# A change to a kernel

A Trainium2 kernel in Tile for eight cores. Each change is traced through the code before it is run; then its result is given, and at the end why.

## The inputs

From the reference program:

~~~python
kernel_name = 'mk_conv_seq_d2_conv_nhwc96_6575f0'
~~~

The reference program's inputs, by name, type and shape, before any split over the cores:

~~~text
x: bfloat16 [4, 128, 96, 96]
L0_conv_g_w: bfloat16 [64, 128]
L0_conv_g_b: bfloat16 [64]
L0_conv_theta_w: bfloat16 [64, 128]
L0_conv_theta_b: bfloat16 [64]
L0_conv_phi_w: bfloat16 [64, 128]
L0_conv_phi_b: bfloat16 [64]
L0_conv_W_w: bfloat16 [128, 64]
L0_conv_W_b: bfloat16 [128]
L0_conv_bn_gamma: bfloat16 [128]
L0_conv_bn_beta: bfloat16 [128]
L0_conv_bn_mean: bfloat16 [128]
L0_conv_bn_var: bfloat16 [128]
L1_conv_g_w: bfloat16 [64, 128]
L1_conv_g_b: bfloat16 [64]
L1_conv_theta_w: bfloat16 [64, 128]
L1_conv_theta_b: bfloat16 [64]
L1_conv_phi_w: bfloat16 [64, 128]
L1_conv_phi_b: bfloat16 [64]
L1_conv_W_w: bfloat16 [128, 64]
L1_conv_W_b: bfloat16 [128]
L1_conv_bn_gamma: bfloat16 [128]
L1_conv_bn_beta: bfloat16 [128]
L1_conv_bn_mean: bfloat16 [128]
L1_conv_bn_var: bfloat16 [128]
~~~

## The kernel

This version passes the check below. Lines that stand in the diff are not repeated here, as marked.

~~~python
import concourse.bass as bass
import concourse.tile as tile
from concourse import mybir
from concourse.libnrt import (
    PhysicalAddress,
    get_dma_mask_from_physical,
    logical_to_physical_core_id,
)
from concourse.masks import make_identity
BF16 = mybir.dt.bfloat16
F32 = mybir.dt.float32
# ... lines 12 to 45 stand in the diff
        xmid = [xs, x2]
        ov = cp.tile([C, 8, HQ], BF16, name="ov")
# ... lines 48 to 203 stand in the diff
                    nid = arm.node_id_4 & 1
                    phys = [logical_to_physical_core_id(base + q, nid, trn_type="TRN2") for q in range(8)]
# ... lines 206 to 328 stand in the diff
~~~

## The check

Each version is built for the chip and then run in the instruction-level simulator with its race detector on. The run must end, and the outputs must be finite and agree with the reference within bounds. A version can fail by a data race, a semaphore race, a deadlock, NaN or inf, wrong values, a read of memory that it has not written, or a refusal by the build. The simulator fills memory that was never written with NaN and refuses most reads of bytes that still belong to an earlier tile. Tile gives a tile its slot at its first write; tiles of one tag take their slots in the order in which the code first writes them, while other ready work may be reordered; a deadlock over slots is found when the kernel is built.

## Change 1, to the kernel above

~~~diff
--- before.py
+++ after.py
@@ -12,34 +12,77 @@
 ALU = mybir.AluOpType
 AX = mybir.AxisListType
 ACTF = mybir.ActivationFunctionType
-PSUM = bass.MemoryType.PSUM
+ENG = mybir.EngineType
 C, CI, H, W = 128, 64, 96, 96
 HQ = 48 * 96
-NCH = 9
-CH = 512
 SHIFT = 32.0
 GW = 66
-PIECES = [(256, [0, 1, 2]), (128, [3, 4]), (256, [5, 6, 7, 8])]
-PIECE_W = [w + len(t) * GW for w, t in PIECES]
-PAIR_COL = {"a": (0, 0), "bc": (0, 128), "de": (1, 0), "fg": (2, 0), "hi": (2, 128)}
-PAIR_TILES = {"a": (0, 0), "bc": (1, 2), "de": (3, 4), "fg": (5, 6), "hi": (7, 8)}
-ORDER = [("bc", 0), ("de", 0), ("fg", 0), ("hi", 0), ("a", 2), ("bc", 1), ("de", 1), ("fg", 1), ("hi", 1)]
-ORDER1 = [("bc", 0), ("de", 0), ("bc", 1), ("a", 2), ("de", 1), ("fg", 0), ("hi", 0), ("fg", 1), ("hi", 1)]
+PIECES = [[0, 1, 2], [3, 4], [5, 6, 7, 8]]
+PIECE_OF = {t: k for k, ts in enumerate(PIECES) for t in ts}
+PIECE_W = [len(t) * (128 + GW) for t in PIECES]
+HALF = [0, 0, 1, 0, 1, 0, 1, 0, 1]
+CHUNKS = [[(512 * c, 512) for c in range(9)], [(512 * c, 512) for c in range(8)] + [(4096, 256), (4352, 256)]]
 def input_shard_spec():
     return {}
+def half_of(side, t):
+    return 1 if (side == 1 and t == 0) else HALF[t]
+def make_groups():
+    seq = []
+    def add(l, ch, side, tiles):
+        seq.extend([(l, ch, side, t)] for t in tiles)
+    a_pair = lambda l, ch: seq.extend([[(l, ch, 0, 0)], [(l, ch, 1, 0)]])
+    L = 0
+    for pr in ((1, 2), (3, 4), (5, 6), (7, 8)):
+        for ch in (0, 1):
+            add(L, ch, 0, pr)
+    for ch in (0, 1):
+        a_pair(L, ch)
+    for pr in ((1, 2), (3, 4), (5, 6), (7, 8)):
+        for ch in (0, 1):
+            add(L, ch, 1, pr)
+    for ch in range(2, 9):
+        add(L, ch, 0, range(1, 9))
+        a_pair(L, ch)
+        add(L, ch, 1, range(1, 9))
+    L = 1
+    for ch in (0, 1):
+        add(L, ch, 0, range(1, 5))
+        a_pair(L, ch)
+        add(L, ch, 1, range(1, 5))
+    for ch in (0, 1):
+        add(L, ch, 0, range(5, 9))
+    for ch in (0, 1):
+        add(L, ch, 1, range(5, 9))
+    for ch in range(2, 8):
+        add(L, ch, 0, range(1, 9))
+        a_pair(L, ch)
+        add(L, ch, 1, range(1, 9))
+    groups = [seq[0:1]]
+    i, n = 1, 3
+    while i < len(seq):
+        groups.append(seq[i:i + n])
+        i += n
+        n = 5 - n
+    for ch in (8, 9):
+        lo = [(L, ch, 0, t) for t in (0, 1, 3, 5, 7)] + [(L, ch, 1, t) for t in (1, 3, 5, 7)]
+        hi = [(L, ch, 1, t) for t in (0, 2, 4, 6, 8)] + [(L, ch, 0, t) for t in (2, 4, 6, 8)]
+        bl = [lo[j:j + 2] for j in range(0, 9, 2)]
+        bh = [hi[j:j + 2] for j in range(0, 9, 2)]
+        banks = [b for p in zip(bl, bh) for b in p]
+        groups += [banks[0:3], banks[3:5], banks[5:8], banks[8:10]]
+    return groups
 def kernel(tc, ins, outs):
     nc = tc.nc
     out = outs[0]
     x_in = ins["x"]
-    pid = nc.sync.partition_id()
-    groups = [list(range(8))]
+    all8 = [list(range(8))]
     with (
         tc.sbuf_pool(name="const", bufs=1) as cp,
         tc.sbuf_pool(name="work", bufs=2) as wp,
-        tc.sbuf_pool(name="pp", bufs=4) as pp,
-        tc.psum_pool(name="ps_s", bufs=2) as ps_s,
+        tc.sbuf_pool(name="pp", bufs=7) as pp,
+        tc.psum_pool(name="ps_s", bufs=1) as ps_s,
         tc.psum_pool(name="ps_acc", bufs=1) as ps_acc,
-        tc.psum_pool(name="ps_m", bufs=2) as ps_m,
+        tc.psum_pool(name="ps_m", bufs=1) as ps_m,
     ):
         xs = cp.tile([C, HQ], BF16, name="xs")
         x2 = cp.tile([C, HQ], BF16, name="x2")
@@ -48,156 +91,181 @@
         th = [cp.tile([128, HQ], BF16, name=f"th{l}") for l in range(2)]
         own = [[cp.tile([128, PIECE_W[k]], BF16, name=f"own{l}_{k}") for k in range(3)] for l in range(2)]
         rcv = [[cp.tile([128, PIECE_W[k]], BF16, name=f"rcv{l}_{k}") for k in range(3)] for l in range(2)]
-        phc = [[[cp.tile([128, PIECES[k][0]], BF16, name=f"phc{l}_{s}_{k}") for k in range(3)] for s in range(2)] for l in range(2)]
-        rcps = cp.tile([128, 2, NCH, 4], F32, name="rcps")
+        rca = [cp.tile([128, 128], BF16, name=f"rca{l}") for l in range(2)]
+        phc = [[[cp.tile([128, len(PIECES[k]) * 128], BF16, name=f"phc{l}_{s}_{k}") for k in range(3)] for s in range(2)] for l in range(2)]
+        rcps = cp.tile([128, 2, 10, 4], F32, name="rcps")
         negc = cp.tile([128, 1], F32, name="negc")
+        warm = cp.tile([128, 1], F32, name="warm")
         ident = cp.tile([128, 128], BF16, name="ident")
-        nc.vector.memset(negc[:], -SHIFT)
-        nc.gpsimd.memset(ov[:, 1:8, :].rearrange("p a b -> p (a b)").bitcast(F32), 0.0)
-        warm = cp.tile([128, 1], F32, name="warm")
-        epst = cp.tile([128, 1], F32, name="epst")
-        nc.vector.memset(epst[:], 1e-5)
-        b_idx = pid // 2
-        h_idx = pid % 2
-        for k in range(3):
-            src = x_in[bass.ds(b_idx, 1), :, bass.ds(h_idx * 48 + 16 * k, 16), :].rearrange("b c h w -> c (b h w)")
-            nc.sync.dma_start(out=xs[:, k * 1536:(k + 1) * 1536], in_=src)
-        make_identity(nc, ident[:])
+        dupid = cp.tile([64, 2, 64], BF16, name="dupid")
+        mhalf = cp.tile([128, 2], F32, name="mhalf")
+        veps = cp.tile([128, 2], F32, name="veps")
+        rstd = cp.tile([128, 2], F32, name="rstd")
+        mean = [cp.tile([128, 1], F32, name=f"mean{l}") for l in range(2)]
         prm = []
         for l in range(2):
+            prm.append({
+                "tp": cp.tile([128, 128], BF16, name=f"tp{l}"),
+                "gw": cp.tile([64, 128], BF16, name=f"gw{l}"),
+                "tb": cp.tile([128, 1], BF16, name=f"tb{l}"),
+                "ww": cp.tile([128, 64], BF16, name=f"ww{l}"),
+                "gb": cp.tile([64, 1], BF16, name=f"gb{l}"),
+                "bn": cp.tile([128, 5], BF16, name=f"bn{l}"),
+                "wt": cp.tile([128, 320], BF16, name=f"wt{l}"),
+                "tbf": cp.tile([128, 1], F32, name=f"tbf{l}"),
+                "inv": cp.tile([128, 1], F32, name=f"inv{l}"),
+                "wsc": cp.tile([128, 64], BF16, name=f"wsc{l}"),
+                "wT": cp.tile([64, 128], BF16, name=f"wT{l}"),
+                "dlt": cp.tile([128, 1], F32, name=f"dlt{l}"),
+                "beff": cp.tile([128, 1], F32, name=f"beff{l}"),
+            })
+        def wload(eng, l):
             g = lambda n: ins[f"L{l}_conv_{n}"][:]
-            d = {}
-            eng = nc.scalar if l == 0 else nc.gpsimd
-            d["tp"] = cp.tile([128, 128], BF16, name=f"tp{l}")
-            eng.dma_start(out=d["tp"][0:64, :], in_=g("theta_w"))
-            eng.dma_start(out=d["tp"][64:128, :], in_=g("phi_w"))
-            d["gw"] = cp.tile([64, 128], BF16, name=f"gw{l}")
-            eng.dma_start(out=d["gw"][:], in_=g("g_w"))
-            d["tb"] = cp.tile([128, 1], BF16, name=f"tb{l}")
-            eng.dma_start(out=d["tb"][0:64, :], in_=g("theta_b")[:, None])
-            eng.dma_start(out=d["tb"][64:128, :], in_=g("theta_b")[:, None])
-            d["ww"] = cp.tile([128, 64], BF16, name=f"ww{l}")
-            nc.gpsimd.dma_start(out=d["ww"][:], in_=g("W_w"))
-            d["gb"] = cp.tile([64, 1], BF16, name=f"gb{l}")
-            nc.gpsimd.dma_start(out=d["gb"][:], in_=g("g_b")[:, None])
-            d["bn"] = cp.tile([128, 5], BF16, name=f"bn{l}")
+            eng.dma_start(out=prm[l]["tp"][0:64, :], in_=g("theta_w"))
+            eng.dma_start(out=prm[l]["tp"][64:128, :], in_=g("phi_w"))
+            eng.dma_start(out=prm[l]["gw"][:], in_=g("g_w"))
+        def bload(eng, l):
+            g = lambda n: ins[f"L{l}_conv_{n}"][:]
+            for h in range(2):
+                eng.dma_start(out=prm[l]["tb"][h * 64:(h + 1) * 64, :], in_=g("theta_b")[:, None])
+        def eload(eng, l):
+            g = lambda n: ins[f"L{l}_conv_{n}"][:]
+            eng.dma_start(out=prm[l]["ww"][:], in_=g("W_w"))
+            eng.dma_start(out=prm[l]["gb"][:], in_=g("g_b")[:, None])
             for j, nm in enumerate(["W_b", "bn_gamma", "bn_beta", "bn_mean", "bn_var"]):
-                nc.gpsimd.dma_start(out=d["bn"][:, j:j + 1], in_=g(nm)[:, None])
-            prm.append(d)
+                eng.dma_start(out=prm[l]["bn"][:, j:j + 1], in_=g(nm)[:, None])
+        make_identity(nc, ident[:])
+        wload(nc.scalar, 0)
+        with tc.manual_schedule(engines={ENG.SP}):
+            for k in range(3):
+                for arm in tc.SwitchCoreId([ENG.SP], n=128):
+                    r = arm.logical % 8
+                    src = x_in[r // 2, :, (r % 2) * 48 + 16 * k:(r % 2) * 48 + 16 * k + 16, :].rearrange("c h w -> c (h w)")
+                    nc.sync.dma_start(out=xs[:, k * 1536:(k + 1) * 1536], in_=src)
+                if k == 0:
+                    bload(nc.sync, 0)
+            eload(nc.sync, 0)
+            wload(nc.sync, 1)
+            bload(nc.sync, 1)
+            eload(nc.sync, 1)
+        nc.vector.memset(negc[:], -SHIFT)
+        nc.vector.memset(rcps[:], 1.0)
         for l in range(2):
             for k in range(3):
-                nc.gpsimd.memset(own[l][k][:, PIECES[k][0]:], 1.0)
-        wts = []
+                nc.gpsimd.memset(own[l][k][:, len(PIECES[k]) * 128:], 1.0)
+        nc.gpsimd.memset(mhalf[:], -0.5)
+        def m_tile(shape, dt, name):
+            return ps_m.tile(shape, dt, name=name, tag="m")
         def prep_weights(l):
             d = prm[l]
-            r = {}
-            pt = ps_m.tile([128, 128], BF16, name="pt", tag="m")
-            nc.tensor.transpose(pt[:], d["tp"][:], ident[:])
-            r["thT"] = cp.tile([128, 2, 64], BF16, name=f"thT{l}")
-            r["pg"] = [cp.tile([128, 128], BF16, name=f"pg{l}_{hh}") for hh in range(2)]
-            for hh in range(2):
-                nc.vector.tensor_copy(r["pg"][hh][:, hh * 64:hh * 64 + 64], pt[:, 64:128])
-            for j in range(2):
-                nc.vector.tensor_copy(r["thT"][:, j, :], pt[:, 0:64])
-            pg = ps_m.tile([128, 64], BF16, name="pg", tag="m")
-            nc.tensor.transpose(pg[:], d["gw"][:], ident[0:64, 0:64])
-            for hh in range(2):
-                nc.vector.tensor_copy(r["pg"][hh][:, 64 - hh * 64:128 - hh * 64], pg[:])
-            r["tbf"] = cp.tile([128, 1], F32, name=f"tbf{l}")
-            nc.vector.tensor_copy(r["tbf"][:], d["tb"][:])
-            wts.append(r)
+            pt = m_tile([128, 192], BF16, "pt")
+            nc.tensor.transpose(pt[:, 0:128], d["tp"][:], ident[:])
+            nc.tensor.transpose(pt[:, 128:192], d["gw"][:], ident[0:64, 0:64])
+            nc.vector.tensor_copy(d["wt"][:, 0:128], pt[:, 64:192])
+            nc.vector.tensor_copy(d["wt"][:, 192:256], pt[:, 0:64])
+            nc.vector.tensor_copy(d["wt"][:, 256:320], pt[:, 0:64])
+            nc.vector.tensor_copy(d["wt"][:, 128:192], pt[:, 64:128])
+            nc.vector.tensor_copy(d["tbf"][:], d["tb"][:])
+        def prep_rstd():
+            for l in range(2):
+                nc.vector.tensor_scalar(out=veps[:, l:l + 1], in0=prm[l]["bn"][:, 4:5], scalar1=1e-5, scalar2=None, op0=ALU.add)
+            nc.gpsimd.tensor_tensor(out=rstd[:], in0=veps[:], in1=mhalf[:], op=ALU.pow)
         def prep_bn(l):
-            d, r = prm[l], wts[l]
+            d = prm[l]
             bn = d["bn"]
-            sq = cp.tile([128, 1], F32, name=f"sq{l}")
-            nc.scalar.activation(sq[:], bn[:, 4:5], ACTF.Sqrt, bias=epst[:], scale=1.0)
-            inv = cp.tile([128, 1], F32, name=f"inv{l}")
-            nc.vector.reciprocal(inv[:], sq[:])
-            nc.vector.tensor_mul(inv[:], inv[:], bn[:, 1:2])
-            wsc = cp.tile([128, 64], BF16, name=f"wsc{l}")
-            nc.vector.tensor_scalar(out=wsc[:], in0=d["ww"][:], scalar1=inv[:, 0:1], scalar2=None, op0=ALU.mult)
-            pw = ps_m.tile([64, 128], BF16, name="pw", tag="m")
-            nc.tensor.transpose(pw[:], wsc[:], ident[:])
-            r["wT"] = cp.tile([64, 128], BF16, name=f"wT{l}")
-            nc.vector.tensor_copy(r["wT"][:], pw[:])
-            pb = ps_m.tile([128, 1], F32, name="pb", tag="m")
-            nc.tensor.matmul(pb[:], lhsT=r["wT"][:], rhs=d["gb"][:], start=True, stop=True)
-            dlt = cp.tile([128, 1], F32, name=f"dlt{l}")
-            nc.vector.tensor_sub(dlt[:], bn[:, 0:1], bn[:, 3:4])
-            beff = cp.tile([128, 1], F32, name=f"beff{l}")
-            nc.vector.scalar_tensor_tensor(out=beff[:], in0=dlt[:], scalar=inv[:, 0:1], in1=bn[:, 2:3], op0=ALU.mult, op1=ALU.add)
-            nc.vector.tensor_add(beff[:], beff[:], pb[:])
-            r["beff"] = beff
+            nc.vector.tensor_mul(d["inv"][:], rstd[:, l:l + 1], bn[:, 1:2])
+            nc.vector.tensor_scalar(out=d["wsc"][:], in0=d["ww"][:], scalar1=d["inv"][:, 0:1], scalar2=None, op0=ALU.mult)
+            nc.vector.tensor_sub(d["dlt"][:], bn[:, 0:1], bn[:, 3:4])
+            nc.vector.scalar_tensor_tensor(out=d["beff"][:], in0=d["dlt"][:], scalar=d["inv"][:, 0:1], in1=bn[:, 2:3], op0=ALU.mult, op1=ALU.add)
+            pw = m_tile([64, 128], BF16, "pw")
+            nc.tensor.transpose(pw[:], d["wsc"][:], ident[:])
+            nc.vector.tensor_copy(d["wT"][:], pw[:])
+        def prep_bn2(l):
+            d = prm[l]
+            pb = m_tile([128, 1], F32, "pb")
+            nc.tensor.matmul(pb[:], lhsT=d["wT"][:], rhs=d["gb"][:], start=True, stop=True)
+            nc.vector.tensor_add(d["beff"][:], d["beff"][:], pb[:])
+        def theta_mm(l, ch, ps):
+            nc.tensor.matmul(ps, lhsT=prm[l]["wt"][:, 192:320], rhs=xmid[l][:, ch * 512:(ch + 1) * 512], start=True, stop=True)
         def theta(l, ch):
-            pth = ps_m.tile([128, CH], F32, name="pth", tag="m")
-            nc.tensor.matmul(pth[:], lhsT=wts[l]["thT"][:].rearrange("p a b -> p (a b)"), rhs=xmid[l][:, ch * CH:(ch + 1) * CH], start=True, stop=True)
-            nc.vector.tensor_scalar(out=th[l][:, ch * CH:(ch + 1) * CH], in0=pth[:], scalar1=wts[l]["tbf"][:, 0:1], scalar2=None, op0=ALU.add)
-        def xtile(l, t):
+            pth = m_tile([128, 512], F32, "pth")
+            theta_mm(l, ch, pth[:])
+            nc.vector.tensor_scalar(out=th[l][:, ch * 512:(ch + 1) * 512], in0=pth[:], scalar1=prm[l]["tbf"][:, 0:1], scalar2=None, op0=ALU.add)
+        def pcol(t):
+            k = PIECE_OF[t]
+            return k, PIECES[k].index(t)
+        def conv(l, t, ps):
             rb, cg = divmod(t, 3)
-            return xmid[l][:].rearrange("c (h w) -> c h w", w=W)[:, rb * 16:(rb + 1) * 16, cg * 32:(cg + 1) * 32]
-        mean = [None, None]
-        def kv(l, k):
-            pairs = [p for p in ("a", "bc", "de", "fg", "hi") if PAIR_COL[p][0] == k]
-            gts = []
-            for pair in pairs:
-                t0, t1 = PAIR_TILES[pair]
-                col = PAIR_COL[pair][1]
-                for hh, t in enumerate((t0, t1)):
-                    pph = ps_m.tile([128, CH], F32, name="pph", tag="m")
-                    nc.tensor.matmul(pph[:], lhsT=wts[l]["pg"][hh][:], rhs=xtile(l, t), start=True, stop=True)
-                    tmp = wp.tile([128, 128], BF16, name="tmp", tag="tmp", bufs=6)
-                    nc.vector.tensor_reduce(
-                        out=tmp[:].rearrange("p (r j) -> p r j", j=16),
-                        in_=pph[:].rearrange("p (r a j b) -> p r j a b", a=2, b=2, j=16),
-                        axis=AX.XY, op=ALU.max)
-                    hs = slice(hh * 64, hh * 64 + 64)
-                    gs = slice(64 - hh * 64, 128 - hh * 64)
-                    nc.vector.tensor_copy(own[l][k][hs, col:col + 128], tmp[hs, :])
-                    if not (pair == "a" and hh == 1):
-                        gts.append((t, tmp, gs))
-                if pair == "a":
-                    m = cp.tile([128, 1], F32, name=f"mean{l}")
-                    nc.vector.tensor_reduce(out=m[:], in_=own[l][k][:, col:col + 128], axis=AX.X, op=ALU.add)
-                    nc.vector.tensor_scalar(out=m[:], in0=m[:], scalar1=1.0 / 128, scalar2=None, op0=ALU.mult)
-                    mean[l] = m
-                nc.vector.tensor_scalar(out=phc[l][0][k][:, col:col + 128], in0=own[l][k][:, col:col + 128], scalar1=mean[l][:, 0:1], scalar2=None, op0=ALU.subtract)
-            nt = len(PIECES[k][1])
-            pgt = ps_m.tile([128, nt, 64], F32, name="pgt", tag="m")
-            for t, tmp, gs in gts:
-                nc.tensor.matmul(pgt[:, PIECES[k][1].index(t), :], lhsT=tmp[:], rhs=ident[:, gs], start=True, stop=True)
-            off = PIECES[k][0]
+            xt = xmid[l][:].rearrange("c (h w) -> c h w", w=W)[:, rb * 16:(rb + 1) * 16, cg * 32:(cg + 1) * 32]
+            nc.tensor.matmul(ps, lhsT=prm[l]["wt"][:, HALF[t] * 64:HALF[t] * 64 + 128], rhs=xt, start=True, stop=True)
+            k, j = pcol(t)
+            nc.vector.tensor_reduce(
+                out=own[l][k][:, j * 128:(j + 1) * 128].rearrange("p (r j) -> p r j", j=16),
+                in_=ps.rearrange("p (r a j b) -> p r j a b", a=2, b=2, j=16),
+                axis=AX.XY, op=ALU.max)
+            if t == 0:
+                mb = cp.tile([64, 1], F32, name=f"mb{l}")
+                mbb = cp.tile([64, 1], BF16, name=f"mbb{l}")
+                nc.vector.tensor_reduce(out=mb[:], in_=own[l][0][0:64, 0:128], axis=AX.X, op=ALU.add)
+                nc.vector.tensor_copy(mbb[:], mb[:])
+                return mbb
+        def mean_dup(l, mbb):
+            pm = m_tile([128, 1], F32, "pm")
+            nc.tensor.matmul(pm[:], lhsT=dupid[:].rearrange("p a b -> p (a b)"), rhs=mbb[:], start=True, stop=True)
+            nc.vector.tensor_copy(mean[l][:], pm[:])
+        def center(l, t0, t1):
+            k, j0 = pcol(t0)
+            _, j1 = pcol(t1)
+            sl = slice(j0 * 128, (j1 + 1) * 128)
+            nc.vector.tensor_scalar(out=phc[l][0][k][:, sl], in0=own[l][k][:, sl], scalar1=mean[l][:, 0:1], scalar2=None, op0=ALU.subtract)
+        def g_transpose(l, k):
+            nt = len(PIECES[k])
+            pgt = m_tile([128, nt, 64], F32, "pgt")
+            for j, t in enumerate(PIECES[k]):
+                gs = slice(64 - HALF[t] * 64, 128 - HALF[t] * 64)
+                nc.tensor.matmul(pgt[:, j, :], lhsT=own[l][k][:, j * 128:(j + 1) * 128], rhs=ident[:, gs], start=True, stop=True)
+            off = nt * 128
             gv = own[l][k][:, off:off + nt * GW].rearrange("p (n e) -> p n e", e=GW)
             nc.vector.tensor_copy(gv[:, :, 0:64], pgt[:])
         def gsl(l, side, t):
-            k = next(k for k in range(3) if t in PIECES[k][1])
-            off = PIECES[k][0] + PIECES[k][1].index(t) * GW
-            src = own if side == 0 else rcv
-            return src[l][k][:, off:off + 65]
-        def phl(l, side, pair, half):
-            k, col = PAIR_COL[pair]
-            return phc[l][side][k][half * 64:(half + 1) * 64, col:col + 128]
-        def step_tiles(l, st):
-            pair, side = st
-            if side == 2:
-                return [(0, 0), (1, 0)], [phl(l, 0, "a", 0), phl(l, 1, "a", 1)]
-            return [(side, t) for t in PAIR_TILES[pair]], [phl(l, side, pair, 0), phl(l, side, pair, 1)]
-        cc = tc.collective(replica_groups=groups, shared_outs=[r[:] for rr in rcv for r in rr] + [ov[:]], sems=15)
-        with cc as cc:
+            k, j = pcol(t)
+            off = len(PIECES[k]) * 128 + j * GW
+            return (own if side == 0 else rcv)[l][k][:, off:off + 65]
+        def phl(l, side, t):
+            k, j = pcol(t)
+            h = half_of(side, t)
+            return phc[l][side][k][h * 64:(h + 1) * 64, j * 128:(j + 1) * 128]
+        shared = [r[:] for rr in rcv for r in rr] + [r[:] for r in rca] + [ov[:]]
+        with tc.collective(replica_groups=all8, shared_outs=shared, sems=16) as cc:
+            def pair_mask(ps):
+                return get_dma_mask_from_physical(ps, ps ^ 1)
+            pair_bits = bin(get_dma_mask_from_physical(0, 1)).count("1")
             def exchange(l, k):
                 sem = cc.sems[l * 3 + k]
-                for arm in tc.SwitchCoreId([mybir.EngineType.Pool], n=128):
+                for arm in tc.SwitchCoreId([ENG.Pool], n=128):
                     ps = arm.pa.phys
                     pa = PhysicalAddress.from_phys(ps ^ 1)
-                    cc.remote_dma(rcv[l][k][:], own[l][k][:], remote_sem=sem, pid=pa.pnc, routing_id=pa.rid,
-                                  dma_engine_mask=get_dma_mask_from_physical(ps, ps ^ 1))
-                cc.wait_inc(sem, bin(get_dma_mask_from_physical(0, 1)).count("1"), acquire=[rcv[l][k][:]])
-            def center_rcv(l, k):
-                w = PIECES[k][0]
-                nc.vector.tensor_scalar(out=phc[l][1][k][:], in0=rcv[l][k][:, 0:w], scalar1=mean[l][:, 0:1], scalar2=None, op0=ALU.subtract)
+                    kw = dict(remote_sem=sem, pid=pa.pnc, routing_id=pa.rid, dma_engine_mask=pair_mask(ps))
+                    cc.remote_dma(rcv[l][k][:], own[l][k][:], **kw)
+                    if k == 0:
+                        cc.remote_dma(rca[l][64:128, :], own[l][0][0:64, 0:128], **kw)
+            def receive(l, k):
+                sem = cc.sems[l * 3 + k]
+                acq = [rcv[l][k][:]] + ([rca[l][64:128, :]] if k == 0 else [])
+                cc.wait_inc(sem, pair_bits * len(acq), acquire=acq)
+                nt = len(PIECES[k])
+                m = mean[l]
+                if k == 0:
+                    nc.vector.tensor_scalar(out=phc[l][1][0][64:128, 0:128], in0=rca[l][64:128, :], scalar1=m[64:128, 0:1], scalar2=None, op0=ALU.subtract)
+                c0 = 128 if k == 0 else 0
+                nc.vector.tensor_scalar(out=phc[l][1][k][:, c0:nt * 128], in0=rcv[l][k][:, c0:nt * 128], scalar1=m[:, 0:1], scalar2=None, op0=ALU.subtract)
             def send_out(ch):
                 sem = cc.sems[6 + ch]
-                sl = slice(ch * CH, (ch + 1) * CH)
-                for arm in tc.SwitchCoreId([mybir.EngineType.Pool], n=256):
+                q0, qn = CHUNKS[1][ch]
+                sl = slice(q0, q0 + qn)
+                dst = out.rearrange("b c (t h) w -> c b t (h w)", t=2)
+                src = ov[:].rearrange("p (b t) q -> p b t q", t=2)
+                for arm in tc.SwitchCoreId([ENG.Pool, ENG.SP], n=256):
                     lg = arm.logical
                     base = lg - lg % 8
                     r = lg % 8
@@ -206,123 +274,228 @@
                     if r == 0:
                         tot = sum(bin(get_dma_mask_from_physical(phys[q], phys[0])).count("1") for q in range(1, 8))
                         cc.wait_inc(sem, tot, acquire=[ov[:, 1:8, sl]])
+                        for t in range(2):
+                            nc.sync.dma_start(out=dst[:, :, t, sl], in_=src[:, :, t, sl])
                     else:
                         pa = PhysicalAddress.from_phys(phys[0])
                         cc.remote_dma(ov[:, r, sl], ov[:, 0, sl], remote_sem=sem, pid=pa.pnc, routing_id=pa.rid,
                                       dma_engine_mask=get_dma_mask_from_physical(phys[r], phys[0]))
-                dst = out.rearrange("b c (t h) w -> c b t (h w)", t=2)
-                src = ov[:].rearrange("p (b t) q -> p b t q", t=2)
-                for t in range(2):
-                    nc.sync.dma_start(out=dst[:, :, t, sl], in_=src[:, :, t, sl])
-            state = {}
+            groups = make_groups()
+            n = len(groups)
+            s_ps, p_sb = {}, {}
+            received = set()
+            total = {}
+            for g in groups:
+                for b in g:
+                    for v in b:
+                        total[v[:2]] = total.get(v[:2], 0) + 1
+            def ensure(i):
+                if i >= n:
+                    return
+                for b in groups[i]:
+                    for (l, ch, side, t) in b:
+                        key = (l, PIECE_OF[t])
+                        if side == 1 and key not in received:
+                            received.add(key)
+                            receive(*key)
+            def width(g):
+                return len(g[0]) * CHUNKS[g[0][0][0]][g[0][0][1]][1]
             def qk(i):
-                l, ch, st = steps[i]
-                _, ph = step_tiles(l, st)
-                s = ps_s.tile([128, 2, CH], F32, name="s", tag="s")
-                state[i] = s
-                for hh in range(2):
-                    nc.tensor.matmul(s[:, hh, :], lhsT=ph[hh], rhs=th[l][hh * 64:(hh + 1) * 64, ch * CH:(ch + 1) * CH], start=True, stop=True)
+                g = groups[i]
+                nb = 2 if i % 2 == 0 else 3
+                s = ps_s.tile([128, nb, 512], F32, name=f"s{nb}", tag=f"s{nb}")
+                s_ps[i] = s
+                cols = max(len(b) for b in g)
+                for c in range(cols):
+                    for j, b in enumerate(g):
+                        if c >= len(b):
+                            continue
+                        l, ch, side, t = b[c]
+                        q0, qn = CHUNKS[l][ch]
+                        h = half_of(side, t)
+                        nc.tensor.matmul(s[:, j, c * qn:(c + 1) * qn], lhsT=phl(l, side, t),
+                                         rhs=th[l][h * 64:(h + 1) * 64, q0:q0 + qn], start=True, stop=True)
+            pvq = []
             def ex(i):
-                p = pp.tile([128, 2, CH], BF16, name="p", tag="p")
-                nc.scalar.activation(p[:], state[i][:], ACTF.Exp, bias=negc[:], scale=1.0)
-                state[i] = p
-            accs = {}
-            def pv(i):
-                l, ch, st = steps[i]
-                k = i % 9
-                if k == 0:
-                    accs[(l, ch)] = [ps_acc.tile([128, 4, 65], F32, name=f"acc{h}", tag=f"acc{h}") for h in range(2)]
-                acc = accs[(l, ch)]
-                tiles, _ = step_tiles(l, st)
-                p = state.pop(i)
-                for jj in range(2):
-                    side, t = tiles[jj]
-                    g1 = gsl(l, side, t)
-                    for qt in range(4):
-                        for h in range(2):
-                            nc.tensor.matmul(acc[h][:, qt, :], lhsT=p[h * 64:(h + 1) * 64, jj, qt * 128:(qt + 1) * 128],
-                                             rhs=g1[h * 64:(h + 1) * 64, :],
-                                             start=(k == 0 and jj == 0 and qt == 0), stop=(k == 8 and jj == 1),
-                                             skip_group_check=True)
-            ys = {}
+                g = groups[i]
+                nb = 2 if i % 2 == 0 else 3
+                w = width(g)
+                p = pp.tile([128, nb, 512], BF16, name=f"p{nb}", tag=f"p{nb}")
+                nc.scalar.activation(p[:, 0:len(g), 0:w], s_ps.pop(i)[:, 0:len(g), 0:w], ACTF.Exp, bias=negc[:], scale=1.0)
+                for j, b in enumerate(g):
+                    for c, v in enumerate(b):
+                        pvq.append((v, p, j, c))
+            accs, done, ys = {}, {}, {}
+            tasks = []
+            def pv(entry):
+                (l, ch, side, t), p, j, c = entry
+                q0, qn = CHUNKS[l][ch]
+                key = (l, ch)
+                if key not in accs:
+                    accs[key] = [ps_acc.tile([128, 4, 65], F32, name=f"acc{h}", tag=f"acc{h}") for h in range(2)]
+                    done[key] = 0
+                acc = accs[key]
+                k = done[key]
+                done[key] += 1
+                g1 = gsl(l, side, t)
+                for qt in range(qn // 128):
+                    for h in range(2):
+                        nc.tensor.matmul(acc[h][:, qt, :], lhsT=p[h * 64:(h + 1) * 64, j, c * qn + qt * 128:c * qn + (qt + 1) * 128],
+                                         rhs=g1[h * 64:(h + 1) * 64, :],
+                                         start=(k == 0 and qt == 0), stop=(done[key] == total[key]),
+                                         skip_group_check=True)
+                return done[key] == total[key]
             def norm(l, ch):
-                a0, a1 = accs.pop((l, ch))
+                a0, a1 = accs[(l, ch)]
+                nq = CHUNKS[l][ch][1] // 128
                 t0 = wp.tile([128, 4, 65], F32, name="t0", tag="t0")
-                nc.vector.tensor_copy(t0[:], a0[:])
-                nc.vector.tensor_add(t0[:], t0[:], a1[:])
-                r = rcps[:, l, ch, :]
-                nc.vector.reciprocal(r, t0[:, :, 64])
+                nc.vector.tensor_copy(t0[:, 0:nq, :], a0[:, 0:nq, :])
+                nc.vector.tensor_add(t0[:, 0:nq, :], t0[:, 0:nq, :], a1[:, 0:nq, :])
+                r = rcps[:, l, ch, 0:nq]
+                nc.vector.reciprocal(r, t0[:, 0:nq, 64])
                 y = wp.tile([128, 4, 64], BF16, name="y", tag="y")
-                nc.vector.tensor_mul(y[:], t0[:, :, 0:64], r.unsqueeze(2).to_broadcast([128, 4, 64]))
+                nc.vector.tensor_mul(y[:, 0:nq, :], t0[:, 0:nq, 0:64], r.unsqueeze(2).to_broadcast([128, nq, 64]))
                 ys[(l, ch)] = y
             def transp(l, ch):
                 y = ys[(l, ch)]
-                pt = ps_m.tile([64, 4, 128], BF16, name="pty", tag="m")
-                for qt in range(4):
+                nq = CHUNKS[l][ch][1] // 128
+                pt = m_tile([64, 4, 128], BF16, "pty")
+                for qt in range(nq):
                     nc.tensor.transpose(pt[:, qt, :], y[:, qt, :], ident[:])
-                yt = wp.tile([64, CH], BF16, name="yt", tag="yt")
-                nc.vector.tensor_copy(yt[:], pt[:].rearrange("p a b -> p (a b)"))
+                yt = wp.tile([64, 512], BF16, name="yt", tag="yt")
+                nc.vector.tensor_copy(yt[:, 0:nq * 128], pt[:, 0:nq, :].rearrange("p a b -> p (a b)"))
                 ys[(l, ch)] = yt
             def wconv(l, ch):
                 yt = ys.pop((l, ch))
-                po = ps_m.tile([128, CH], F32, name="po", tag="m")
-                nc.tensor.matmul(po[:], lhsT=wts[l]["wT"][:], rhs=yt[:], start=True, stop=True)
-                sl = slice(ch * CH, (ch + 1) * CH)
+                q0, qn = CHUNKS[l][ch]
+                po = m_tile([128, 512], F32, "po")
+                nc.tensor.matmul(po[:, 0:qn], lhsT=prm[l]["wT"][:], rhs=yt[:, 0:qn], start=True, stop=True)
+                sl = slice(q0, q0 + qn)
                 dst = x2[:, sl] if l == 0 else ov[:, 0, sl]
-                nc.vector.scalar_tensor_tensor(out=dst, in0=po[:], scalar=wts[l]["beff"][:, 0:1], in1=xmid[l][:, sl], op0=ALU.add, op1=ALU.add)
-            nc.scalar.activation(warm[:], negc[:], ACTF.Exp)
-            prep_weights(0)
-            theta(0, 0)
-            for k in range(3):
-                kv(0, k)
-                exchange(0, k)
-            for k in range(3):
-                center_rcv(0, k)
-            for ch in range(1, 9):
-                theta(0, ch)
-            prep_bn(0)
-            prep_weights(1)
-            prep_bn(1)
-            steps = [(l, ch, st) for l in range(2) for ch in range(NCH) for st in (ORDER if l == 0 else ORDER1)]
-            n = len(steps)
-            def chunk_post(l, ch, slot):
-                if slot == 0:
-                    norm(l, ch)
-                elif slot == 2:
-                    transp(l, ch)
-                elif slot == 3:
-                    wconv(l, ch)
-                    if l == 1:
-                        send_out(ch)
-                elif slot == 4 and l == 0:
-                    theta(1, ch)
-                elif slot == 5 and l == 0 and ch in (2, 5, 8):
-                    k = ch // 3
-                    kv(1, k)
-                    exchange(1, k)
-                    center_rcv(1, k)
-            for i in range(n):
-                slot = i % 9
-                l, ch, _ = steps[i]
-                if i == 0:
-                    qk(0)
-                    qk(1)
-                ex(i)
-                if i + 2 < n:
-                    nl = steps[i + 2]
-                    if not (nl[0] == 1 and l == 0):
+                nc.vector.scalar_tensor_tensor(out=dst, in0=po[:, 0:qn], scalar=prm[l]["beff"][:, 0:1], in1=xmid[l][:, sl], op0=ALU.add, op1=ALU.add)
+                if l == 1:
+                    send_out(ch)
+            mb1 = []
+            def conv_task(t):
+                ps = m_tile([128, 512], F32, "pph")
+                r = conv(1, t, ps[:])
+                if r is not None:
+                    mb1.append(r)
+                if t in (2, 4, 6, 8):
+                    center(1, t - 1 if t > 2 else 0, t)
+            def g_task(k):
+                g_transpose(1, k)
+                exchange(1, k)
+            def finish_chunk(l, ch, i):
+                norm(l, ch)
+                new = [(0, i + 1, lambda: transp(l, ch)), (0, i + 2, lambda: wconv(l, ch))]
+                if l == 0:
+                    if ch == 8:
+                        for t in PIECES[2]:
+                            new.append((1, i + 3, lambda t=t: conv_task(t)))
+                        new.append((1, i + 3, lambda: g_task(2)))
+                        new.append((1, i + 3, lambda: theta(1, ch)))
+                    else:
+                        new.append((1, i + 3, lambda: theta(1, ch)))
+                        if ch == 2:
+                            new.append((1, i + 4, lambda: conv_task(0)))
+                            new.append((1, i + 4, lambda: mean_dup(1, mb1[0])))
+                            new.append((1, i + 4, lambda: conv_task(1)))
+                            new.append((1, i + 4, lambda: conv_task(2)))
+                            new.append((1, i + 4, lambda: g_task(0)))
+                        if ch == 5:
+                            new.append((1, i + 4, lambda: conv_task(3)))
+                            new.append((1, i + 4, lambda: conv_task(4)))
+                            new.append((1, i + 4, lambda: g_task(1)))
+                tasks.extend(new)
+            def run_tasks(i, cap):
+                for _ in range(cap):
+                    best = None
+                    for k, (pr, e, f) in enumerate(tasks):
+                        if e <= i and (best is None or pr < tasks[best][0]):
+                            best = k
+                    if best is None:
+                        return
+                    tasks.pop(best)[2]()
+            with tc.manual_schedule(engines={ENG.PE, ENG.Activation, ENG.DVE}):
+                nc.scalar.activation(warm[:], negc[:], ACTF.Exp)
+                nc.vector.tensor_scalar(out=dupid[:], in0=ident[0:64, 0:64].unsqueeze(1).to_broadcast([64, 2, 64]), scalar1=1.0 / 128, scalar2=None, op0=ALU.mult)
+                prep_weights(0)
+                sa = ps_s.tile([128, 3, 512], F32, name="s3", tag="s3")
+                sb = ps_s.tile([128, 2, 512], F32, name="s2", tag="s2")
+                ka = [ps_acc.tile([128, 512], F32, name=f"ka{h}", tag=f"acc{h}") for h in range(2)]
+                def theta_act(ch, ps):
+                    theta_mm(0, ch, ps)
+                    nc.scalar.activation(th[0][:, ch * 512:(ch + 1) * 512], ps, ACTF.Identity, bias=prm[0]["tbf"][:], scale=1.0)
+                mbb = conv(0, 0, sa[:, 0, :])
+                theta_act(0, sb[:, 0, :])
+                conv(0, 1, sa[:, 1, :])
+                mean_dup(0, mbb)
+                center(0, 0, 1)
+                theta_act(1, sb[:, 1, :])
+                qk(0)
+                conv(0, 2, sa[:, 2, :])
+                center(0, 2, 2)
+                conv(0, 3, ka[0][:])
+                qk(1)
+                conv(0, 4, ka[1][:])
+                center(0, 3, 4)
+                g_transpose(0, 0)
+                exchange(0, 0)
+                def kv_tail(t):
+                    ka = ps_acc.tile([128, 512], F32, name=f"ka{HALF[t]}", tag=f"acc{HALF[t]}")
+                    conv(0, t, ka[:])
+                for i in range(n):
+                    ex(i)
+                    ensure(i + 3)
+                    if i + 2 < n:
                         qk(i + 2)
-                if slot == 1:
-                    pv(i - 1)
-                if slot != 0:
-                    pv(i)
-                prev = (l, ch - 1) if ch > 0 else (l - 1, 8)
-                if prev[0] >= 0 and not (l == 1 and ch == 0):
-                    chunk_post(prev[0], prev[1], slot)
-                if l == 0 and ch == 8 and slot == 8:
-                    for s in range(9):
-                        chunk_post(0, 8, s)
-                    qk(i + 1)
-                    qk(i + 2)
-            for s in range(9):
-                chunk_post(1, 8, s)
+                    if i == 0:
+                        kv_tail(5)
+                        kv_tail(6)
+                        center(0, 5, 6)
+                        g_transpose(0, 1)
+                        exchange(0, 1)
+                    elif i == 1:
+                        kv_tail(7)
+                        kv_tail(8)
+                        center(0, 7, 8)
+                    elif i == 2:
+                        g_transpose(0, 2)
+                        exchange(0, 2)
+                        tasks.append((0, 6, prep_rstd))
+                        tasks.append((0, 8, lambda: prep_bn(0)))
+                        tasks.append((0, 8, lambda: prep_bn2(0)))
+                        for ch in range(2, 9):
+                            tasks.append((1 if ch > 2 else 0, 5, lambda ch=ch: theta(0, ch)))
+                        tasks.append((0, 10, lambda: prep_weights(1)))
+                        tasks.append((0.5, 12, lambda: prep_bn(1)))
+                        tasks.append((0.5, 12, lambda: prep_bn2(1)))
+                    if i >= 3:
+                        budget = 5 if i % 2 else 4
+                        fin = False
+                        cur = None
+                        k = 0
+                        while budget and k < len(pvq) and not fin:
+                            v = pvq[k][0]
+                            if cur is None:
+                                open_ = [c for c in accs if done[c] < total[c]]
+                                cur = open_[0] if open_ else v[:2]
+                            if v[:2] != cur:
+                                k += 1
+                                continue
+                            fin = pv(pvq.pop(k))
+                            budget -= 1
+                        if fin:
+                            finish_chunk(cur[0], cur[1], i)
+                        run_tasks(i, 1)
+                i = n
+                while pvq or tasks:
+                    cur = None
+                    while pvq:
+                        v = pvq[0][0]
+                        fin = pv(pvq.pop(0))
+                        if fin:
+                            finish_chunk(v[0], v[1], i)
+                            break
+                    run_tasks(i + 100, 100)
~~~

### Trace

1. Hunks in order.
- Constants: `PIECES` becomes tile lists, `HALF` and `CHUNKS` appear, and `make_groups` builds the schedule.
- Pools: `pp` has 7 buffers under tags p2 and p3. `ps_s`, `ps_acc` and `ps_m` have 1 each, under tags s2, s3, acc0, acc1 and m.
- Loads: parameter tiles are allocated up front, and x is loaded in `SwitchCoreId` arms. The memset of `ov[:, 1:8, :]` is removed.
- Weights: one `wt` of 320 columns, and rstd by `ALU.pow` on gpsimd.
- Conv, mean and center: the reduce writes `own` directly, the mean goes through `dupid`, and `rca` is added.
- Collective: 16 semaphores, two remote DMAs for piece 0, and `receive` split from `exchange`.
- `send_out`: arms on Pool and SP, with the output DMA only at r == 0.
- Main loop: groups of 3 and 2 banks, a task list, and manual order on PE, Activation and DVE.

2. PSUM space. s3 takes 3 banks, s2 takes 2, acc0 and acc1 take 1 each, and m takes 1. That is 8 of 8. `ka` is 512 fp32, exactly one bank. It fits.

3. SBUF space. xs, x2, th and ov take 110592 bytes; own and rcv 4*3492 = 13968; phc 9216; pp 7*5*1024 = 35840; wp about 5152. Small tiles add a few KiB. The total is near 180 KiB, well under about 208 KiB.

4. Weight layout. `pt` holds theta 0:64, phi 64:128, g 128:192. `wt` is then phi, g, phi, theta, theta. HALF 0 takes columns 0:128 (phi, g); HALF 1 takes 64:192 (g, phi). `gs = slice(64 - HALF[t] * 64, ...)` picks the g rows in both cases, and `phl` picks the phi rows. `rhs=th[l][h * 64:...]` matches because theta is duplicated. The layout agrees.

5. Does the bf16 sum `mbb` hurt accuracy? The mean is subtracted from every key, local and received, so it shifts all logits of a query equally and cancels in the softmax. Only the centring of the exponent moves slightly.

6. Tile 0 of the peer. The peer sends `own[l][0][0:64, 0:128]` into `rca[l][64:128, :]`, and `receive` writes `phc[l][1][0][64:128, 0:128]`. `half_of(1, 0)` is 1, so `phl` reads exactly those rows. Rows 0:64 of rca and of that phc block are never read. `c0 = 128` keeps the other subtract off these columns. No unwritten read here.

7. Semaphores. Piece 0 sends two DMAs on one semaphore, and the wait is `pair_bits * len(acq)` with len 2, the full sum. Could one DMA's increments satisfy it alone? Each contributes `pair_bits`, so neither reaches 2*pair_bits. Indices run 0..5 and 6..15 for chunks 0..9, so 16 suffice.

8. Opening order. `sb` is read by both `theta_act` calls before `qk(0)` takes s2; `sa` is reduced by conv 0, 1 and 2 before `qk(1)` takes s3. Group 0 is tile 1 chunk 0; group 1 is tile 2 chunk 0 and tiles 1, 2 chunk 1. `center(0, 0, 1)` and `center(0, 2, 2)` precede them. `qk(2)` needs tiles 3, 4 (centred); `qk(3)` at step 1 needs tile 5 (centred at step 0); `qk(5)` at step 3 needs 7, 8 (centred at step 1). All writers come first.

9. Can p slots deadlock? Activation would wait for a pv placed later on PE, while PE waits for that exp. Chunks 0 and 1 interleave, and only one is open.
- Steps 3 to 13: chunk 0 consumes 5, 1, 2, 0, 2, 1, 1, 2, 1, 1, 2 = 18, finishing at step 13.
- Step 14 consumes entries 2, 3, 6, 7, which frees group 1. Group 15 is the eighth p3 tile and needs group 1 at step 15. It is free by one step.
- Group 16 needs group 2 (entries 4, 5), done at step 3. Group 17 needs group 3 (6, 7, 8), done at 14. Group 18 takes the slot of group 10 (24, 25), done at 10.
- Chunk 1 finishes at step 17 and chunk 2 at 21, with the backlog gone.
Seven buffers are enough.

10. Layer boundary. Layer 0 has 162 banks; the last is in group 65, so chunk 8 finishes at step 65. With one task a step: transp 66, wconv 67, conv of 5, 6, 7, 8 at 68..71, `g_task(2)` 72, theta 73.
- Group 73 first needs layer 1 tiles 5, 6; `qk(73)` is at step 71, and `center(1, 5, 6)` ran at 69.
- Group 74 needs 7, 8; `qk(74)` is at step 72, and the center ran at 71.
- Side 1 of tile 5 is entry 190, in group 76; `ensure(76)` is at step 73, after the exchange at 72.
- First layer-1 side-1 use is group 67; `ensure` is at step 64, and `g_task(0)` runs near step 33.

11. Could older tasks delay step 10? Thetas of layer 0 end by step 21, conv 0..2 with g near 33, conv 3, 4 with g near 49, and theta(1, 7) at 60. The list is empty at 65. `theta(0, 2)` runs at step 5, and chunk 2 first appears in `qk(15)` at step 13. `prep_bn2(0)` runs at 9, before wconv at 15.

12. Layer 1 tail. Chunk 0 finishes at step 77 and chunk 1 at 81; group 77's slot is taken at 83, after its entries go at 77. 306 banks end exactly at group 122, so group 123 is odd and gets 3 banks. Two 256-column tiles share a bank; `lo` banks hold only half 0 and `hi` banks only half 1, so no bank mixes row tiles. The last pair has one tile each, so `width` is 256 and every column read was written.

13. acc groups. `start=(k == 0 and qt == 0)` is the first matmul in each acc bank. The Trainium skill's PSUM page says a first_mm clears bits over the whole bank and later matmuls overwrite where clear, so qt 1..3 start correctly. acc0 and acc1 separate the row tiles.

14. The removed memset. Does anything still read `ov[:, 1:8]` unwritten? Only the r == 0 arm reads it, after `cc.wait_inc(sem, tot, acquire=[ov[:, 1:8, sl]])`. Other cores no longer write `out`; earlier they wrote zeros outside slot 0, so only the r == 0 output could have matched the reference.

15. `ALU.pow` on gpsimd has SBUF fp32 operands, so the rule that GpSimd cannot touch PSUM is met. The Trainium skill does not say whether pow is offered there; a small residue of risk remains. `veps` and `mhalf` are both written before it.

16. Weighing. No fault was reached. The riskiest access is `qk(73)` reading phc of layer 1 tile 5, closed by `center(1, t - 1 if t > 2 else 0, t)` at step 69; the p3 reuse at step 15 is closed by the pv loop of step 14. The version is expected to pass.

Verdict before the run: it passes the check (chance of passing: 82 in 100).

### Result

The version passed the check.

## Why change 1 passed

A near version read memory that it had not written, or went out of bounds:

~~~text
concourse.bass_interp.WorkerFailure: Worker process crashed during simulation: 1 (exit code 1), 2 (exit code 1), 5 (exit code 1), 6 (exit code 1)
Worker 1 raised RuntimeError: Attempt to read data for sbuf tensor wt1_172 (id: 66) accessed memory that's uninitialized
(The other workers' errors are in this exception's `raised`, and on stderr.)
~~~

From that version to this one:

~~~diff
--- before.py
+++ after.py
@@ -469,7 +469,7 @@
                         for ch in range(2, 9):
                             tasks.append((1 if ch > 2 else 0, 5, lambda ch=ch: theta(0, ch)))
-                        tasks.append((2, 10, lambda: prep_weights(1)))
-                        tasks.append((2, 12, lambda: prep_bn(1)))
-                        tasks.append((2, 12, lambda: prep_bn2(1)))
+                        tasks.append((0, 10, lambda: prep_weights(1)))
+                        tasks.append((0.5, 12, lambda: prep_bn(1)))
+                        tasks.append((0.5, 12, lambda: prep_bn2(1)))
                     if i >= 3:
                         budget = 5 if i % 2 else 4
~~~

The easiest break was the order of layer-1 tasks. `prep_weights(1)` writes `wt1`, and `theta(1, 0)` reads its columns 192:320. Both are entries in `tasks`, run one per step by priority. Under `tc.manual_schedule` the order in which the code emits them is the order on PE and DVE, and no dependence makes a read wait for a write emitted later. The code only names `tc.manual_schedule` and does not state this rule, but the message bears it out.

Here `tasks.append((0, 10, lambda: prep_weights(1)))` runs at step 10. `theta(1, 0)` becomes eligible at 16 and runs at 24, behind the remaining layer-0 thetas.

The near version gave the task priority 2. By hand count, the priority-1 thetas 4 to 7 then take steps 10 to 13, transp and wconv of chunk 0 take 14 and 15, and theta 8 takes 16. At 17 `theta(1, 0)` beats `prep_weights(1)` and reads the unwritten tile. That fits the message, "sbuf tensor wt1_172 ... accessed memory that's uninitialized". The message does not name the reader; by this count `theta(1, 0)` is the first read of `wt1` in the emitted order. The moved `prep_bn(1)` and `prep_bn2(1)` do not write `wt1`.

The trace in hindsight. The recounts agree: chunk 0 finishes at step 13, chunk 1 at 17, chunk 2 at 21, chunk 8 at 65; `g_task(0)` runs at 33, `g_task(1)` at 49, `theta(1, 7)` at 60; 306 banks end at group 122. Step 9 (p slots) and step 10 (layer boundary) carried the forecast. The gap is in step 11, which times the thetas, convs and `prep_bn2(0)` but leaves out `prep_weights(1)`, the writer of `wt1`. Step 16 therefore names `qk(73)` as riskiest, while the near version failed by reading `wt1` before its write. Step 15 left open whether pow is offered on gpsimd; the pass shows that the build and simulator accept it, and no chip run is shown.

To carry over. When a change puts weight preparation and its readers into one priority queue under a manual schedule, count the step at which each runs and check that the writer is emitted before its first reader.
